# A change to a kernel

A Trainium2 kernel in raw Bass. Each change is traced through the code before it is run; then its result is given, and at the end why.

## The inputs

From the reference program:

~~~python
kernel_name = 'mk_flamingo_gated_d1_seqx_r8_8a0301'
~~~

The reference program's inputs, by name, type and shape:

~~~text
x: float32 [128, 64, 128]
ctx_1024: float32 [128, 64, 128]
g_xattn: float32 [1]
g_ffn: float32 [1]
L0_xattn_W_q: float32 [128, 128]
L0_xattn_b_q: float32 [128]
L0_xattn_W_k: float32 [128, 128]
L0_xattn_b_k: float32 [128]
L0_xattn_W_v: float32 [128, 128]
L0_xattn_b_v: float32 [128]
L0_xattn_W_o: float32 [128, 128]
L0_xattn_b_o: float32 [128]
L0_ffn_w_red: float32 [128, 16]
L0_ffn_wg: float32 [8, 16]
L0_ffn_W1: float32 [8, 128, 256]
L0_ffn_b1: float32 [8, 256]
L0_ffn_W2: float32 [8, 256, 128]
L0_ffn_b2: float32 [8, 128]
~~~

## The kernel

This version passes the check below. Parts that the changes do not touch are left out, as marked.

~~~python
from contextlib import ExitStack
import concourse.bass as bass
from concourse import mybir
ALU = mybir.AluOpType
ACT = mybir.ActivationFunctionType
F32 = mybir.dt.float32
BF16 = mybir.dt.bfloat16
U32 = mybir.dt.uint32
I32 = mybir.dt.int32
AX_X = mybir.AxisListType.X
P = 128
D = 128
H = 16
DK = D // H
S = 64
B = 128
N = B * S
UNIT = P
CU = 4
CT = CU * UNIT
NC_ = N // CT
NU = N // UNIT
GH = 8
G = H // GH
HR = P // GH
CJ = 4
EPS = 1e-5
ISC = float(DK) ** -0.5
NE = 8
GD = 16
HID = 256
HH = HID // P
NT = N // P + NE
RW = D + 4
R_RSTD, R_MEAN, R_GATE, R_ID = D, D + 1, D + 2, D + 3
NB = 8
def gated_block(nc, x, ctx_in, g_xattn, g_ffn, W_q, b_q, W_k, b_k, W_v, b_v, W_o, b_o, w_red, wg, W1, b1, W2, b2, out):
    es = ExitStack()
    with es:
        def sb(name, shape, dt=F32):
            return es.enter_context(nc.sbuf_tensor(name, shape, dt))
        def pb(name, shape, dt=F32):
            return es.enter_context(nc.psum_tensor(name, shape, dt))
        def sem(name):
            return es.enter_context(nc.semaphore(name))
        x_t = x.rearrange("(t two) s d -> (two s) t d", two=2)
        c_t = ctx_in.rearrange("(t two) s d -> (two s) t d", two=2)
        out_rows = out.rearrange("b s d -> (b s) d")
        records = nc.dram_tensor("records", [NT * P, RW], F32, kind="Internal").ap()
        ident = sb("ident", [P, P])
# ... lines 51 to 54 left out
        hmask = sb("hmask", [P, GH])
        one = sb("one", [1, 1])
        bv = sb("bv", [P, D])
        bo = sb("bo", [P, D])
        tgbo = sb("tgbo", [P, D])
        gx = sb("gx", [P, 1])
        tg = sb("tg", [P, 1])
        ksum = sb("ksum", [P, 32])
        mhalf = sb("mhalf", [P, CU])
        tri = sb("tri", [P, P], BF16)
        ones = sb("ones", [P, P], BF16)
        rank = sb("rank", [P, NE])
        tile_no = sb("tile_no", [P, NT])
        tile_i = sb("tile_i", [P, NT], I32)
        token = sb("token", [P, NU], I32)
        blank = sb("blank", [P, RW])
        tgf = sb("tgf", [P, 1])
        gf = sb("gf", [P, 1])
        wred = sb("wred", [P, GD])
        wredT = sb("wredT", [GD, P])
# ... lines 75 to 77 left out
        wgT = sb("wgT", [GD, NE])
        nrm = sb("nrm", [NE, 4])
        wc = sb("wc", [P, NE])
        b1s = sb("b1s", [NE * HH, P])
        b1c = sb("b1c", [P, NE, HH])
        eid = sb("eid", [P, NT], I32)
        pos = sb("pos", [P, NU], U32)
        XR = sb("XR", [P, NU, RW])
        X = XR[:, :, 0:D]
        XC = [sb(f"XC{i}", [P, CU, D]) for i in range(2)]
        C = [sb(f"C{i}", [P, CU, D]) for i in range(2)]
        st = sb("st", [P, CU, 6])
        mv = sb("mv", [P, CU, 2])
        ve = sb("ve", [P, CU])
        rstd = sb("rstd", [P, CU])
        shift = sb("shift", [P, CU])
        xn = sb("xn", [P, CU, D])
        xT = sb("xT", [P, CT])
        cT = sb("cT", [P, CT])
# ... lines 97 to 102 left out
        V = [sb(f"V{i}", [P, CU, H, 32]) for i in range(2)]
        mx = sb("mx", [P, CU, G, GH, HR])
        PT = [sb(f"PT{i}", [P, H, S]) for i in range(2)]
        rec = sb("rec", [P, CJ * S])
        OT = [sb(f"OT{i}", [P, CJ, S]) for i in range(2)]
        lg, ex, ky, ta = (V[0][:, i].rearrange("p h r -> p (h r)").rearrange("p (u e) -> p u e", e=NE) for i in range(CU))
        tb, pf, tot, cmpb = (V[1][:, i].rearrange("p h r -> p (h r)").rearrange("p (u e) -> p u e", e=NE) for i in range(CU))
        wq, wk = (PT[0][:, 2 * i:2 * i + 2, :].rearrange("p h q -> p (h q)") for i in range(2))
        brow = PT[1][0:1, 0:2 * P // 32, :].rearrange("p h q -> p (h q)").rearrange("p (i g h r) -> p i g h r", i=2, g=G, h=GH)
        small = PT[0][:, :, :].rearrange("p h q -> p (h q)")
        gT = [xT, cT]
        kd0 = Kd[0][:, :, :, :].rearrange("p g h t -> p (g h t)").bitcast(F32)
        kd1 = Kd[1][:, :, :, :].rearrange("p g h t -> p (g h t)").bitcast(F32)
        w1 = kd0[:, 0:NE * HID].rearrange("p (e h) -> p e h", e=NE)
# ... lines 117 to 120 left out
        at = RW * NB
# ... lines 122 to 130 left out
        s2p = [pb(f"s2p{i}", [P, 512]) for i in range(2)]
        s1p = [pb(f"s1p{i}", [P, 512]) for i in range(2)]
        pvp = pb("pvp", [P, 512])
        m0 = pb("m0", [P, 512])
        m1 = pb("m1", [P, 512])
# ... lines 136 to 138 left out
        x_in = [sem(f"x_in{i}") for i in range(2)]
# ... lines 140 to 153 left out
        xb_ok = sem("xb_ok")
# ... lines 155 to 162 left out
        k_sb = sem("k_sb")
# ... lines 164 to 167 left out
        mx_ok = sem("mx_ok")
        mT_ps = sem("mT_ps")
        s2_ps = sem("s2_ps")
        pt_ok = sem("pt_ok")
        pv_ps = sem("pv_ps")
        rec_ok = sem("rec_ok")
        ot_ok = sem("ot_ok")
        o_ps = sem("o_ps")
        x1_ok = sem("x1_ok")
# ... lines 177 to 182 left out
        wgT_ok = sem("wgT_ok")
# ... lines 184 to 186 left out
        gs1 = sem("gs1")
        g_stat = sem("g_stat")
        g_rstd = sem("g_rstd")
        g_xn = sem("g_xn")
        g_pay = sem("g_pay")
        g_tr = sem("g_tr")
        g_xT = sem("g_xT")
        g_lg = sem("g_lg")
        g_lgv = sem("g_lgv")
        diff_ok = sem("diff_ok")
        ex_ok = sem("ex_ok")
# ... lines 198 to 213 left out
        scat = [sem(f"scat{i}") for i in range(NB)]
        NW = 5 + 2 * CJ + 3 + 4
        def steps(eng, step):
            for s in range(4):
                step(s, s % 2, s < NC_, s >= 1, s >= 2)
            with eng.Fori(2, NC_ // 2 - 1, 1) as i:
                for p in range(2):
                    step(2 * i + p, p, True, True, True)
            for s in range(NC_ - 2, NC_ + 2):
                step(s, s % 2, s < NC_, s < NC_ + 1, True)
        def settle(eng):
            eng.sem_inc(passed, 1)
        def kd_count(s, p):
            return 256 * ((s + 1) // 2) if isinstance(s, int) else 128 * (s + p)
        def pairs(eng, step):
            for p in range(2):
                step(p, p)
            with eng.Fori(1, NC_ // 2, 1) as i:
                for p in range(2):
                    step(2 * i + p, p)
        def tiles(eng, step):
            for k in range(NB):
                step(k, k, min(k, 2), True)
            with eng.Fori(1, NT // NB, 1) as i:
                for q in range(NB):
                    step(NB * i + q, q, 2, True)
            for k in range(NT, NT + 2):
                step(k, k % NB, 3 if k > NT else 2, False)
        block = es.enter_context(nc.Block())
        @block.sync
        def _(sp):
# ... lines 245 to 256 left out
            sp.dma_start(gx[:, :], g_xattn.rearrange("(o n) -> o n", o=1).to_broadcast([P, 1])).then_inc(w_in, 16)
            sp.dma_start(gf[:, :], g_ffn.rearrange("(o n) -> o n", o=1).to_broadcast([P, 1])).then_inc(w_in, 16)
            sp.dma_start(wred[:, :], w_red).then_inc(w_in, 16)
            sp.dma_start(wgs[:, :], wg).then_inc(w_in, 16)
            sp.dma_start(b1s[:, :], b1.rearrange("e (m p) -> (e m) p", m=HH)).then_inc(w_in, 16)
            for c in range(2):
                sp.dma_start(XC[c][:, :, :], x_t[:, CU * c:CU * c + CU]).then_inc(x_in[c], 16)
                sp.dma_start(C[c][:, :, :], c_t[:, CU * c:CU * c + CU]).then_inc(c_in[c], 16)
            def step(s, p, proj, peak, attend):
                if not isinstance(s, int) or s + 2 < NC_:
                    sp.wait_ge(cT_ps, s + 1)
                    cu = bass.ds(CU * (s + 2), CU)
                    sp.wait_ge(xb_ok, s + 1)
                    sp.dma_start(XC[p][:, :, :], x_t[:, cu]).then_inc(x_in[p], 16)
                    sp.dma_start(C[p][:, :, :], c_t[:, cu]).then_inc(c_in[p], 16)
                if proj:
                    if isinstance(s, int) and s == 0:
                        sp.wait_ge(memset_done, 2)
                    if not isinstance(s, int) or s >= 2:
                        sp.wait_ge(s1_ps, 2 * CU * (s - 1))
                    sp.wait_ge(kb_ok, 2 * s + 2)
                    for g in range(G):
                        for h in range(GH):
                            r = slice(HR * h, HR * h + DK)
                            sp.dma_start(Kd[p][r, g, h, :], kb[r, g, :]).then_inc(kd_in[p], 16)
            steps(sp, step)
            sp.wait_ge(s1_ps, 2 * NU)
            sp.dma_start(w1[:, :, :], W1.rearrange("e c h -> c e h")).then_inc(we_in, 16)
            for e in range(NE):
                sp.dma_start(w2[:, e], W2.rearrange("e (m p) c -> e p m c", m=HH)[e]).then_inc(we_in, 16)
            sp.dma_start(kd1[:, 0:NE * D],
                         b2.rearrange("(o e) c -> o (e c)", o=1).to_broadcast([P, NE * D])).then_inc(we_in, 16)
            sp.wait_ge(rec_out, 16 * NU)
            sp.wait_ge(g_lgv, NC_)
            def load(i, q):
                if not isinstance(i, int):
                    sp.wait_ge(scat[q], (i - q) * (16 // NB))
                sp.dma_start(rr[q], records[bass.ds(P * i, P), :]).then_inc(r_in[q], 16)
# ... lines 295 to 302 left out
        def _(pool):
# ... lines 304 to 347 left out
            def norm(c, p):
                pool.wait_ge(stats, c + 1)
                nc.gpsimd.tensor_tensor(rstd[:, :], ve[:, :], mhalf[:, :], ALU.pow).then_inc(rstd_ok, 1)
                pool.wait_ge(rstd_ok, c + 1)
                if not isinstance(c, int) or c >= 1:
                    pool.wait_ge(xT_ps, c)
                settle(pool)
                for u in range(CU):
                    i = nc.gpsimd.tensor_scalar(xn[:, u, :], XC[p][:, u, :],
                                                mv[:, u, 0:1], rstd[:, u:u + 1], ALU.subtract, ALU.mult)
                i.then_inc(xn_ok, 1)
                for u in range(CU):
                    i = nc.gpsimd.tensor_tensor(X[:, bass.ds(CU * c + u, 1), :].rearrange("p o d -> p (o d)"),
                                                XC[p][:, u, :], tgbo[:, :], ALU.add)
                i.then_inc(xb_ok, 1)
            pairs(pool, norm)
            def gate_norm(c, p):
                pool.wait_ge(g_stat, c + 1)
                nc.gpsimd.tensor_tensor(rstd[:, :], ve[:, :], mhalf[:, :], ALU.pow).then_inc(g_rstd, 1)
                pool.wait_ge(g_rstd, c + 1)
                nc.gpsimd.tensor_tensor(shift[:, :], mv[:, :, 0], rstd[:, :], ALU.mult)
                nc.gpsimd.tensor_copy(XR[:, bass.ds(CU * c, CU), R_MEAN], mv[:, :, 0])
                nc.gpsimd.tensor_copy(XR[:, bass.ds(CU * c, CU), R_RSTD], rstd[:, :]).then_inc(g_pay, 1)
                pool.wait_ge(g_pay, 2 * c + 1)
                settle(pool)
                nc.gpsimd.tensor_scalar(shift[:, :], shift[:, :], -1.0, None, ALU.mult).then_inc(g_pay, 1)
            pairs(pool, gate_norm)
            pool.wait_ge(fill_ok, 16)
            pool.wait_ge(pos_ok, 1)
            pool.wait_ge(gate_ok, 1)
            for u in range(NU):
                nc.gpsimd.indirect_dma_start(out=records, out_offset=bass.IndirectOffsetOnAxis(ap=pos[:, u:u + 1], axis=0),
                                             in_=XR[:, u, :], in_offset=None).then_inc(rec_out, 16)
            def scatter(i, q):
                pool.wait_ge(f_out, i + 1)
                settle(pool)
                nc.gpsimd.indirect_dma_start(
                    out=out_rows, out_offset=bass.IndirectOffsetOnAxis(ap=rr[q][:, R_ID:R_ID + 1].bitcast(U32), axis=0),
                    in_=fo[q], in_offset=None, bounds_check=N - 1, oob_is_err=False).then_inc(scat[q], 16)
            def tstep(k, q, head, tail):
                if head >= 2:
                    scatter(k - 2, (q + NB - 2) % NB)
            tiles(pool, tstep)
        @block.scalar
        def _(act):
# ... lines 393 to 399 left out
            def exp(s, u):
                c = s - 2
                for g in range(G):
                    act.wait_ge(s2_ps, 2 * CU * c + 2 * u + g + 1)
                    if u < 2:
                        if not isinstance(s, int) or s >= 3:
                            act.wait_ge(pv_ps, CU * c + u - 1)
                    else:
                        act.wait_ge(pv_ps, CU * c + u - 1)
                    nc.scalar.activation(PT[u % 2][:, GH * g:GH * g + GH, :], s2p[g][:, :].rearrange("p (h q) -> p h q", h=GH),
                                         ACT.Exp).then_inc(pt_ok, 1)
            def step(s, p, proj, peak, attend):
                if proj:
                    act.wait_ge(xT_ps, s + 1)
                    nc.scalar.activation(xT[:, :], m0[:, :], ACT.Copy).then_inc(xT_sb, 1)
                    act.wait_ge(cT_ps, s + 1)
                    nc.scalar.activation(cT[:, :], m1[:, :], ACT.Copy).then_inc(cT_sb, 1)
                if attend:
                    exp(s, 0)
                if proj:
                    if not isinstance(s, int) or s >= 1:
                        act.wait_ge(kd_in[1 - p], kd_count(s, p))
                    for g, m in enumerate((m0, m1)):
                        act.wait_ge(k_ps, 2 * s + g + 1)
                        nc.scalar.activation(kb[:, g, :], m[:, :], ACT.Identity, bias=b16[:, 1, g:g + 1]).then_inc(kb_ok, 1)
                if attend:
                    for u in range(1, CU):
                        exp(s, u)
                if proj:
                    for g, m in enumerate((m0, m1)):
                        nc.scalar.activation(kT[p][:, g, :], m[:, :], ACT.Identity, bias=b16[:, 1, g:g + 1]).then_inc(k_sb, 1)
                if peak:
                    if isinstance(s, int) and s == 1:
                        act.wait_ge(hm_ok, 3)
                    act.wait_ge(qm_ok, 2 * s)
                    for h in range(GH):
                        a = nc.scalar.activation(Qd[1 - p][:, 1, h, :], Q16[1 - p][:, 1, :], ACT.Copy, scale=hmask[:, h:h + 1])
                    a.then_inc(qd_a, 1)
                if proj:
                    for g, m in enumerate(s1p):
                        act.wait_ge(q_ps, 2 * s + g + 1)
                        nc.scalar.activation(Q16[p][:, g, :], m[:, :], ACT.Identity, bias=b16[:, 0, g:g + 1],
                                             scale=ISC).then_inc(q_sb, 1)
            steps(act, step)
            def gate_xn(c, p):
                act.wait_ge(g_pay, 2 * c + 2)
                if not isinstance(c, int) or c >= 1:
                    act.wait_ge(g_tr, c)
                for u in range(CU):
                    i = nc.scalar.activation(xn[:, u, :], X[:, bass.ds(CU * c + u, 1), :].rearrange("p o d -> p (o d)"),
                                             ACT.Identity, bias=shift[:, u:u + 1], scale=rstd[:, u:u + 1])
                i.then_inc(g_xn, 1)
            def gate_copy(c, p):
                gate_xn(c, p)
                act.wait_ge(g_tr, c + 1)
                if not isinstance(c, int) or c >= 2:
                    act.wait_ge(g_lg, c - 1)
                nc.scalar.activation(gT[p][:, :], s2p[p][:, :], ACT.Copy).then_inc(g_xT, 1)
            pairs(act, gate_copy)
            act.wait_ge(diff_ok, 1)
            nc.scalar.activation(ex, lg, ACT.Exp).then_inc(ex_ok, 1)
            act.wait_ge(eid_ok, 1)
            def tstep(k, q, head, tail):
                if head >= 1 and (tail or k == NT):
                    i, p = k - 1, 1 - q % 2
                    e = act.value_load(eid[0:1, bass.ds(i, 1)], min_val=0, max_val=NE - 1)
                    act.wait_ge(f_h, i + 1)
                    if not isinstance(i, int) or i >= 2:
                        act.wait_ge(f_o, i - 1)
                    for m in range(HH):
                        a = nc.scalar.activation(fh[p][:, m, :], s1p[p][:, P * m:P * m + P], ACT.Gelu,
                                                 bias=b1c[:, bass.ds(e, 1), m])
                    a.then_inc(f_g, 1)
            tiles(act, tstep)
        @block.vector
        def _(dve):
# ... lines 476 to 484 left out
            def stat(c, p):
                dve.wait_ge(x_in[p], 16 * (c // 2) + 16 if isinstance(c, int) else 8 * (c - p) + 16)
                if not isinstance(c, int) or c >= 1:
                    dve.wait_ge(xn_ok, c)
                for u in range(CU):
                    i = nc.vector.bn_stats(st[:, u, :], XC[p][:, u, :])
                i.then_inc(stat_step, 1)
                dve.wait_ge(stat_step, 2 * c + 1)
                settle(dve)
                for u in range(CU):
                    i = nc.vector.bn_aggr(mv[:, u, :], st[:, u, :])
                i.then_inc(stat_step, 1)
                dve.wait_ge(stat_step, 2 * c + 2)
                nc.vector.tensor_scalar_add(ve[:, :], mv[:, :, 1], EPS).then_inc(stats, 1)
            def peak_of(s, u):
                for g in range(G):
                    dve.wait_ge(s1_ps, 2 * CU * (s - 1) + 2 * u + g + 1)
                    if u == 0 and g == 0 and (not isinstance(s, int) or s >= 2):
                        dve.wait_ge(mT_ps, 2 * s - 2)
                    nc.vector.tensor_reduce(mx[:, u, g, :, DK], s1p[g][:, :].rearrange("p (h k) -> p h k", h=GH),
                                            AX_X, ALU.max).then_inc(mx_ok, 1)
            def norm_of(s, u):
                n = CU * (s - 2) + u
                dve.wait_ge(pv_ps, n + 1)
                nc.vector.reciprocal(rec[:, :], pvp[:, CJ * S:2 * CJ * S]).then_inc(rec_ok, 1)
                dve.wait_ge(rec_ok, n + 1)
                if u >= 2 or not isinstance(s, int) or s >= 3:
                    dve.wait_ge(o_ps, n - 1)
                nc.vector.tensor_tensor(OT[u % 2][:, :, :].rearrange("p g q -> p (g q)"), pvp[:, 0:CJ * S], rec[:, :],
                                        ALU.mult).then_inc(ot_ok, 1)
            def x1_of(s, u):
                n = CU * (s - 2) + u
                dve.wait_ge(o_ps, n + 1)
                dve.wait_ge(xb_ok, s - 1)
                xu = X[:, bass.ds(n, 1), :].rearrange("p o d -> p (o d)")
                nc.vector.scalar_tensor_tensor(out=xu, in0=m2[:, 0:D], scalar=tg[:, 0:1], in1=xu,
                                               op0=ALU.mult, op1=ALU.add).then_inc(x1_ok, 1)
            vc = [0]
            def link(i):
                vc[0] += 1
                i.then_inc(chain, 1)
                dve.wait_ge(chain, vc[0])
            nc.vector.memset(nrm[:, 3:4], 0.5)
            link(nc.vector.tensor_tensor(wg2[:, :], wgs[:, :], wgs[:, :], ALU.mult))
            nc.vector.tensor_reduce(nrm[:, 0:1], wg2[:, :], AX_X, ALU.add).then_inc(nrm_ok, 1)
            dve.wait_ge(nrm_ok, 2)
            link(nc.vector.tensor_scalar_max(nrm[:, 2:3], nrm[:, 1:2], 1e-4))
            link(nc.vector.reciprocal(nrm[:, 0:1], nrm[:, 2:3]))
            nc.vector.tensor_scalar(wgn[:, :], wgs[:, :], nrm[:, 0:1], None, ALU.mult).then_inc(wgn_ok, 1)
            dve.wait_ge(setup_t, 2)
            nc.vector.tensor_copy(b1c[:, :, :].rearrange("p e m -> p (e m)"), s1p[0][:, 0:NE * HH])
            nc.vector.tensor_copy(wredT[:, :], m1[0:GD, 0:P]).then_inc(wgT_ok, 1)
            dve.wait_ge(setup_t, 3)
            nc.vector.tensor_copy(wgT[:, :], m2[0:GD, 0:NE]).then_inc(wgT_ok, 1)
            dve.wait_ge(setup_t, 4)
            nc.vector.tensor_copy(wc[:, :], pvp[:, 0:NE]).then_inc(wc_ok, 1)
            stat(0, 0)
            def step(s, p, proj, peak, attend):
                if peak:
                    peak_of(s, 0)
                if attend:
                    norm_of(s, 0)
                if peak:
                    peak_of(s, 1)
                if attend:
                    norm_of(s, 1)
                    x1_of(s, 0)
                if peak:
                    peak_of(s, 2)
                    peak_of(s, 3)
                if proj and (not isinstance(s, int) or s + 1 < NC_):
                    stat(s + 1, 1 - p)
                if attend:
                    norm_of(s, 2)
                    x1_of(s, 1)
                if peak:
                    for g, m in enumerate(s1p):
                        dve.wait_ge(mT_ps, 2 * (s - 1) + g + 1)
                        nc.vector.tensor_tensor(Q16[1 - p][:, g, :], Q16[1 - p][:, g, :], m[:, :],
                                                ALU.subtract).then_inc(qm_ok, 1)
                    dve.wait_ge(qm_ok, 2 * s - 1)
                    if isinstance(s, int) and s == 1:
                        dve.wait_ge(hm_ok, 3)
                    for h in range(GH):
                        i = nc.vector.tensor_scalar(Qd[1 - p][:, 0, h, :], Q16[1 - p][:, 0, :], hmask[:, h:h + 1], None, ALU.mult)
                    i.then_inc(qd_v, 1)
                if attend:
                    norm_of(s, 3)
                    x1_of(s, 2)
                if proj:
                    for g in range(G):
                        dve.wait_ge(q_sb, 2 * s + g + 1)
                        i = nc.vector.tensor_copy(qb[:, g, :], Q16[p][:, g, :])
                    i.then_inc(qb_ok, 1)
                if attend:
                    x1_of(s, 3)
                if proj:
                    dve.wait_ge(v_ps, s + 1)
                    if isinstance(s, int) and s < 2:
                        dve.wait_ge(setup_p, 2)
                    for b in range(2):
                        r = slice(S * b, S * b + S)
                        i = nc.vector.tensor_tensor(
                            V[p][r, :, :, HR * b:HR * b + DK],
                            m0[r, :].rearrange("p (u h d) -> p u h d", u=CU, h=H),
                            bv[r, :].rearrange("p (o h d) -> p o h d", o=1, h=H).to_broadcast([S, CU, H, DK]), ALU.add)
                    i.then_inc(v_sb, 1)
            steps(dve, step)
            def gate_stat(c, p):
                if not isinstance(c, int) or c >= 1:
                    dve.wait_ge(g_xn, c)
                else:
                    dve.wait_ge(x1_ok, NU)
                for u in range(CU):
                    i = nc.vector.bn_stats(st[:, u, :], X[:, bass.ds(CU * c + u, 1), :].rearrange("p o d -> p (o d)"))
                i.then_inc(gs1, 1)
                dve.wait_ge(gs1, 2 * c + 1)
                settle(dve)
                for u in range(CU):
                    i = nc.vector.bn_aggr(mv[:, u, :], st[:, u, :])
                i.then_inc(gs1, 1)
                dve.wait_ge(gs1, 2 * c + 2)
                nc.vector.tensor_scalar_add(ve[:, :], mv[:, :, 1], EPS).then_inc(g_stat, 1)
            def gate_keep(c, p):
                dve.wait_ge(g_lg, c + 1)
                nc.vector.tensor_copy(lg[:, bass.ds(CU * c, CU), :],
                                      s1p[p][:, 0:CU * NE].rearrange("p (u e) -> p u e", e=NE)).then_inc(g_lgv, 1)
            def gate(c, p):
                gate_stat(c, p)
                if not isinstance(c, int) or c >= 1:
                    gate_keep(c - 1, 1 - p)
            pairs(dve, gate)
            gate_keep(NC_ - 1, 1)
            dve.wait_ge(g_lgv, NC_)
            def col(a, n=1):
                return small[:, a * NU:a * NU + n * NU]
            def wide(ap):
                return ap.rearrange("p (u o) -> p u o", o=1).to_broadcast([P, NU, NE])
            def per_expert(ap):
                return ap.rearrange("p (o e) -> p o e", o=1).to_broadcast([P, NU, NE])
            link(nc.vector.tensor_reduce(col(0), lg, AX_X, ALU.max))
            nc.vector.tensor_tensor(lg, lg, wide(col(0)), ALU.subtract).then_inc(diff_ok, 1)
            dve.wait_ge(ex_ok, 1)
            nc.vector.tensor_reduce(col(1), ex, AX_X, ALU.add)
            link(nc.vector.tensor_reduce(col(2), ex, AX_X, ALU.max))
            link(nc.vector.reciprocal(col(3), col(1)))
            link(nc.vector.tensor_tensor(col(4), col(2), col(3), ALU.mult))
            dve.wait_ge(setup_a, 4)
            nc.vector.tensor_scalar(XR[:, :, R_GATE], col(4), tgf[:, 0:1], None, ALU.mult).then_inc(gate_ok, 1)
            link(nc.vector.tensor_tensor(ky, ex, wide(col(2)), ALU.is_equal))
            link(nc.vector.tensor_tensor(ky, ky, per_expert(rank[:, :]), ALU.mult))
# ... lines 636 to 671 left out
            def ft_norm(i, q):
                p = q % 2
                if isinstance(i, int):
                    dve.wait_ge(r_in[q], 16 * (i // NB) + 16)
                else:
                    dve.wait_ge(r_in[q], (i - q) * (16 // NB) + 16)
                if not isinstance(i, int) or i >= 2:
                    dve.wait_ge(f_tr, i - 1)
                nc.vector.tensor_scalar(fx[p], rr[q][:, 0:D], rr[q][:, R_MEAN:R_MEAN + 1], rr[q][:, R_RSTD:R_RSTD + 1],
                                        ALU.subtract, ALU.mult).then_inc(f_xn, 1)
            def ft_copy(i, q):
                p = q % 2
                dve.wait_ge(f_tr, i + 1)
                if not isinstance(i, int) or i >= 2:
                    dve.wait_ge(f_h, i - 1)
                nc.vector.tensor_copy(fxT[p], s2p[p][:, 0:P]).then_inc(f_xT, 1)
            def stage(i, q):
                p = q % 2
                e = dve.value_load(eid[0:1, bass.ds(i, 1)], min_val=0, max_val=NE - 1)
                if not isinstance(i, int) or i >= 2:
                    dve.wait_ge(f_h, i - 1)
                nc.vector.tensor_copy(w1s[p], w1[:, bass.ds(e, 1), :].rearrange("p o h -> p (o h)")).then_inc(f_w, 1)
            def ft_out(i, q):
                p = q % 2
                e = dve.value_load(eid[0:1, bass.ds(i, 1)], min_val=0, max_val=NE - 1)
                dve.wait_ge(f_o, i + 1)
                nc.vector.tensor_tensor(ft[p], (m0, m1)[p][:, 0:D], b2r[:, bass.ds(e, 1), :].rearrange("p o c -> p (o c)"),
                                        ALU.add).then_inc(f_t, 1)
                dve.wait_ge(f_t, i + 1)
                if not isinstance(i, int) or i >= NB:
                    dve.wait_ge(scat[q], (i - q) * (16 // NB))
                nc.vector.scalar_tensor_tensor(out=fo[q], in0=ft[p], scalar=rr[q][:, R_GATE:R_GATE + 1],
                                               in1=rr[q][:, 0:D], op0=ALU.mult, op1=ALU.add).then_inc(f_out, 1)
# ... lines 705 to 725 left out
        def _(pe):
# ... lines 727 to 741 left out
            def scores2(s, u, p):
                for g in range(G):
                    n = 2 * CU * (s - 2) + 2 * u + g
                    if u or not isinstance(s, int) or s >= 3:
                        pe.wait_ge(pt_ok, n - 1)
                    if u == 0:
                        pe.wait_ge(qd_a if g else qd_v, s - 1)
                    for b in range(2):
                        t = slice(UNIT * u + S * b, UNIT * u + S * b + S)
                        i = nc.tensor.matmul(s2p[g][S * b:S * b + S, :].rearrange("p (h q) -> p h q", h=GH),
                                             kT[p][:, g, t], Qd[p][:, g, :, t], start=True, stop=True)
                    i.then_inc(s2_ps, 1)
            def scores1(s, u, p):
                for g in range(G):
                    n = 2 * CU * (s - 1) + 2 * u + g
                    if u or not isinstance(s, int) or s >= 2:
                        pe.wait_ge(mx_ok, n - 1)
                    for b in range(2):
                        t = slice(UNIT * u + S * b, UNIT * u + S * b + S)
                        i = nc.tensor.matmul(s1p[g][S * b:S * b + S, :].rearrange("p (h q) -> p h q", h=GH),
                                             qb[:, g, t], Kd[p][:, g, :, t], start=True, stop=True)
                    i.then_inc(s1_ps, 1)
            def values(s, u, p):
                n = CU * (s - 2) + u
                pe.wait_ge(pt_ok, 2 * n + 2)
                if u == 0:
                    pe.wait_ge(v_sb, s - 1)
                if u or not isinstance(s, int) or s >= 3:
                    pe.wait_ge(ot_ok, n)
                for j in range(CJ):
                    nc.tensor.matmul(pvp[32 * j:32 * j + 32, CJ * S:2 * CJ * S], ksum[:, :],
# ... lines 773 to 779 left out
            def project_out(s, u):
                n = CU * (s - 2) + u
                pe.wait_ge(ot_ok, n + 1)
                if u or not isinstance(s, int) or s > 2:
                    pe.wait_ge(x1_ok, n)
                for g in range(4):
                    for b in range(2):
                        i = nc.tensor.matmul(m2[S * b:S * b + S, 0:D], OT[u % 2][:, g, :], wo[:, b, g, :],
                                             start=(g == 0), stop=(g == 3), skip_group_check=True)
                i.then_inc(o_ps, 1)
            def step(s, p, proj, peak, attend):
                if proj:
                    pe.wait_ge(xn_ok, s + 1)
                    if not isinstance(s, int) or s >= 1:
# ... lines 794 to 840 left out
                if proj:
                    for g, m in enumerate(s1p):
                        if peak:
                            pe.wait_ge(qm_ok, 2 * (s - 1) + g + 1)
                        nc.tensor.matmul(m[:, :], w16[:, 0, g].rearrange("p h r -> p (h r)"), xT[:, :], start=True,
                                         stop=True).then_inc(q_ps, 1)
                if attend:
                    project_out(s, 2)
                if proj:
                    pe.wait_ge(k_sb, 2 * s + 2)
                    for u in range(CU):
                        i = nc.tensor.matmul(m0[:, D * u:D * u + D], cT[:, UNIT * u:UNIT * u + UNIT], wv[:, :],
                                             start=(u == 0), stop=(u == CU - 1), skip_group_check=True)
                    i.then_inc(v_ps, 1)
                if attend:
                    project_out(s, 3)
            steps(pe, step)
            def gate_logits(c, p):
                pe.wait_ge(g_xT, c + 1)
                if isinstance(c, int) and c < 2:
                    pe.wait_ge(mx_ok, 2 * NU)
                else:
                    pe.wait_ge(g_lgv, c - 1)
                for u in range(CU):
                    i = nc.tensor.matmul(s1p[p][:, NE * u:NE * u + NE], gT[p][:, UNIT * u:UNIT * u + UNIT], wc[:, :],
                                         start=(u == 0), stop=(u == CU - 1), skip_group_check=True)
                i.then_inc(g_lg, 1)
            def gate_tr(c, p):
                pe.wait_ge(g_xn, c + 1)
                if isinstance(c, int) and c < 2:
                    pe.wait_ge(pt_ok, 2 * NU)
                else:
                    pe.wait_ge(g_xT, c - 1)
                for u in range(CU):
                    i = nc.tensor.transpose(s2p[p][:, UNIT * u:UNIT * u + UNIT], xn[:, u, :], ident[:, :])
                i.then_inc(g_tr, 1)
                if not isinstance(c, int) or c >= 1:
                    gate_logits(c - 1, 1 - p)
            pairs(pe, gate_tr)
            gate_logits(NC_ - 1, 1)
            pe.wait_ge(oh_ok, 1)
            nc.tensor.matmul(m0[:, :], tri[:, :], oh[:, :, :].rearrange("p u e -> p (u e)"), start=True, stop=True).then_inc(cnt_ps, 1)
            nc.tensor.matmul(m1[:, :], ones[:, :], oh[:, :, :].rearrange("p u e -> p (u e)"), start=True, stop=True).then_inc(cnt_ps, 1)
            pe.wait_ge(eid_ok, 1)
            pe.wait_ge(we_in, 16 * (2 + NE))
            def tstep(k, q, head, tail):
                p = q % 2
                if tail:
                    pe.wait_ge(f_xn, k + 1)
                    if not isinstance(k, int) or k >= 2:
                        pe.wait_ge(f_xT, k - 1)
                    nc.tensor.transpose(s2p[p][:, 0:P], fx[p], ident[:, :]).then_inc(f_tr, 1)
                if head >= 1 and (tail or k == NT):
                    i, r = k - 1, 1 - p
                    pe.wait_ge(f_xT, i + 1)
                    pe.wait_ge(f_w, i + 1)
                    if not isinstance(i, int) or i >= 2:
                        pe.wait_ge(f_g, i - 1)
                    for m in range(HH):
                        j = nc.tensor.matmul(s1p[r][:, P * m:P * m + P], w1s[r][:, P * m:P * m + P], fxT[r],
                                             start=(m == 0), stop=(m == HH - 1), skip_group_check=True)
                    j.then_inc(f_h, 1)
                if head >= 2:
                    i = k - 2
                    e = pe.value_load(eid[0:1, bass.ds(i, 1)], min_val=0, max_val=NE - 1)
                    pe.wait_ge(f_g, i + 1)
                    if not isinstance(i, int) or i >= 2:
                        pe.wait_ge(f_t, i - 1)
                    for m in range(HH):
                        j = nc.tensor.matmul((m0, m1)[p][:, 0:D], fh[p][:, m, :],
                                             w2[:, bass.ds(e, 1), m, :].rearrange("p o c -> p (o c)"),
                                             start=(m == 0), stop=(m == HH - 1))
                    j.then_inc(f_o, 1)
            tiles(pe, tstep)
_INS = ["x", "ctx_1024", "g_xattn", "g_ffn", "L0_xattn_W_q", "L0_xattn_b_q", "L0_xattn_W_k", "L0_xattn_b_k",
        "L0_xattn_W_v", "L0_xattn_b_v", "L0_xattn_W_o", "L0_xattn_b_o", "L0_ffn_w_red", "L0_ffn_wg",
        "L0_ffn_W1", "L0_ffn_b1", "L0_ffn_W2", "L0_ffn_b2"]
def kernel(**inputs):
# ... lines 919 to 924 left out
    for name in _INS:
        a = _np.ascontiguousarray(inputs[name])
        arrays[f"in_{name}"] = a
        args.append(nc.dram_tensor(f"in_{name}", a.shape, _mybir.dt.from_np(a.dtype), kind="ExternalInput").ap())
    args.append(nc.dram_tensor("out_0", (B, S, D), F32, kind="ExternalOutput").ap())
# ... lines 930 to 933 left out
~~~

## The check

Each version is built for the chip and then run in the instruction-level simulator with its race detector on. The run must end, and the outputs must be finite and agree with the reference within bounds. A version can fail by a data race, a semaphore race, a deadlock, NaN or inf, wrong values, a read of memory that it has not written, or a refusal by the build. The simulator fills memory that was never written with NaN and refuses most reads of bytes that still belong to an earlier tile. The race detector takes semaphore waits and drains, with what follows from them, as order. Queue order serves between TensorE's matmuls and transposes, except in the row-tile case below; on another engine it does not order a compute instruction's write after an earlier compute instruction's read, whatever the distance. It also counts as data races, when nothing orders them, two engines on one PSUM bank and 32-partition quadrant, reads included; two matmuls from different row tiles of one tiling mode into one bank and quadrant; and two Pool instructions in which different Q7 cores both read or both write the same 16 partitions, the cores being counted from each operand's start partition. A wait on an engine's compute instruction covers its earlier compute instructions. Most reads of SBUF or PSUM bytes last written under another tensor's name are refused, padding included.

## Change 1, to the kernel above

~~~diff
--- before.py
+++ after.py
@@ -55,7 +55,6 @@
         hmask = sb("hmask", [P, GH])
         one = sb("one", [1, 1])
         bv = sb("bv", [P, D])
-        bo = sb("bo", [P, D])
         tgbo = sb("tgbo", [P, D])
         gx = sb("gx", [P, 1])
         tg = sb("tg", [P, 1])
@@ -65,8 +64,6 @@
         ones = sb("ones", [P, P], BF16)
         rank = sb("rank", [P, NE])
         tile_no = sb("tile_no", [P, NT])
-        tile_i = sb("tile_i", [P, NT], I32)
-        token = sb("token", [P, NU], I32)
         blank = sb("blank", [P, RW])
         tgf = sb("tgf", [P, 1])
         gf = sb("gf", [P, 1])
@@ -78,7 +75,6 @@
         wgT = sb("wgT", [GD, NE])
         nrm = sb("nrm", [NE, 4])
         wc = sb("wc", [P, NE])
-        b1s = sb("b1s", [NE * HH, P])
         b1c = sb("b1c", [P, NE, HH])
         eid = sb("eid", [P, NT], I32)
         pos = sb("pos", [P, NU], U32)
@@ -90,7 +86,12 @@
         mv = sb("mv", [P, CU, 2])
         ve = sb("ve", [P, CU])
         rstd = sb("rstd", [P, CU])
-        shift = sb("shift", [P, CU])
+        gst = sb("gst", [P, CU, 6])
+        gmv = sb("gmv", [P, CU, 2])
+        gve = sb("gve", [P, CU])
+        grstd = sb("grstd", [P, CU])
+        wmean = sb("wmean", [GD, 2])
+        lg = sb("lg", [P, NU, NE])
         xn = sb("xn", [P, CU, D])
         xT = sb("xT", [P, CT])
         cT = sb("cT", [P, CT])
@@ -105,12 +106,13 @@
         PT = [sb(f"PT{i}", [P, H, S]) for i in range(2)]
         rec = sb("rec", [P, CJ * S])
         OT = [sb(f"OT{i}", [P, CJ, S]) for i in range(2)]
-        lg, ex, ky, ta = (V[0][:, i].rearrange("p h r -> p (h r)").rearrange("p (u e) -> p u e", e=NE) for i in range(CU))
+        ex, ky, ta, _ = (V[0][:, i].rearrange("p h r -> p (h r)").rearrange("p (u e) -> p u e", e=NE) for i in range(CU))
         tb, pf, tot, cmpb = (V[1][:, i].rearrange("p h r -> p (h r)").rearrange("p (u e) -> p u e", e=NE) for i in range(CU))
-        wq, wk = (PT[0][:, 2 * i:2 * i + 2, :].rearrange("p h q -> p (h q)") for i in range(2))
+        wq, wk, bo, b1s = (PT[0][:, 2 * i:2 * i + 2, :].rearrange("p h q -> p (h q)") for i in range(4))
+        b1s = b1s[0:NE * HH, :]
+        tile_i, token = eid, pos[:, :].bitcast(I32)
         brow = PT[1][0:1, 0:2 * P // 32, :].rearrange("p h q -> p (h q)").rearrange("p (i g h r) -> p i g h r", i=2, g=G, h=GH)
         small = PT[0][:, :, :].rearrange("p h q -> p (h q)")
-        gT = [xT, cT]
         kd0 = Kd[0][:, :, :, :].rearrange("p g h t -> p (g h t)").bitcast(F32)
         kd1 = Kd[1][:, :, :, :].rearrange("p g h t -> p (g h t)").bitcast(F32)
         w1 = kd0[:, 0:NE * HID].rearrange("p (e h) -> p e h", e=NE)
@@ -188,6 +190,7 @@
         g_stat = sem("g_stat")
         g_rstd = sem("g_rstd")
         g_xn = sem("g_xn")
+        g_cp = sem("g_cp")
         g_pay = sem("g_pay")
         g_tr = sem("g_tr")
         g_xT = sem("g_xT")
@@ -214,23 +217,19 @@
         scat = [sem(f"scat{i}") for i in range(NB)]
         NW = 5 + 2 * CJ + 3 + 4
         def steps(eng, step):
+            def at(s):
+                step(s, s % 2, s < NC_, 1 <= s <= NC_, 2 <= s <= NC_ + 1, s >= 3)
             for s in range(4):
-                step(s, s % 2, s < NC_, s >= 1, s >= 2)
+                at(s)
             with eng.Fori(2, NC_ // 2 - 1, 1) as i:
                 for p in range(2):
-                    step(2 * i + p, p, True, True, True)
-            for s in range(NC_ - 2, NC_ + 2):
-                step(s, s % 2, s < NC_, s < NC_ + 1, True)
+                    step(2 * i + p, p, True, True, True, True)
+            for s in range(NC_ - 2, NC_ + 3):
+                at(s)
         def settle(eng):
             eng.sem_inc(passed, 1)
         def kd_count(s, p):
             return 256 * ((s + 1) // 2) if isinstance(s, int) else 128 * (s + p)
-        def pairs(eng, step):
-            for p in range(2):
-                step(p, p)
-            with eng.Fori(1, NC_ // 2, 1) as i:
-                for p in range(2):
-                    step(2 * i + p, p)
         def tiles(eng, step):
             for k in range(NB):
                 step(k, k, min(k, 2), True)
@@ -262,12 +261,10 @@
             for c in range(2):
                 sp.dma_start(XC[c][:, :, :], x_t[:, CU * c:CU * c + CU]).then_inc(x_in[c], 16)
                 sp.dma_start(C[c][:, :, :], c_t[:, CU * c:CU * c + CU]).then_inc(c_in[c], 16)
-            def step(s, p, proj, peak, attend):
+            def step(s, p, proj, peak, attend, gate):
                 if not isinstance(s, int) or s + 2 < NC_:
                     sp.wait_ge(cT_ps, s + 1)
                     cu = bass.ds(CU * (s + 2), CU)
-                    sp.wait_ge(xb_ok, s + 1)
-                    sp.dma_start(XC[p][:, :, :], x_t[:, cu]).then_inc(x_in[p], 16)
                     sp.dma_start(C[p][:, :, :], c_t[:, cu]).then_inc(c_in[p], 16)
                 if proj:
                     if isinstance(s, int) and s == 0:
@@ -279,6 +276,12 @@
                         for h in range(GH):
                             r = slice(HR * h, HR * h + DK)
                             sp.dma_start(Kd[p][r, g, h, :], kb[r, g, :]).then_inc(kd_in[p], 16)
+                if not isinstance(s, int) or s + 2 < NC_:
+                    if gate:
+                        sp.wait_ge(g_tr, s - 2)
+                    else:
+                        sp.wait_ge(xb_ok, s + 1)
+                    sp.dma_start(XC[p][:, :, :], x_t[:, cu]).then_inc(x_in[p], 16)
             steps(sp, step)
             sp.wait_ge(s1_ps, 2 * NU)
             sp.dma_start(w1[:, :, :], W1.rearrange("e c h -> c e h")).then_inc(we_in, 16)
@@ -360,18 +363,27 @@
                     i = nc.gpsimd.tensor_tensor(X[:, bass.ds(CU * c + u, 1), :].rearrange("p o d -> p (o d)"),
                                                 XC[p][:, u, :], tgbo[:, :], ALU.add)
                 i.then_inc(xb_ok, 1)
-            pairs(pool, norm)
-            def gate_norm(c, p):
+            norm(0, 0)
+            def gate_norm(c):
                 pool.wait_ge(g_stat, c + 1)
-                nc.gpsimd.tensor_tensor(rstd[:, :], ve[:, :], mhalf[:, :], ALU.pow).then_inc(g_rstd, 1)
+                nc.gpsimd.tensor_tensor(grstd[:, :], gve[:, :], mhalf[:, :], ALU.pow).then_inc(g_rstd, 1)
                 pool.wait_ge(g_rstd, c + 1)
-                nc.gpsimd.tensor_tensor(shift[:, :], mv[:, :, 0], rstd[:, :], ALU.mult)
-                nc.gpsimd.tensor_copy(XR[:, bass.ds(CU * c, CU), R_MEAN], mv[:, :, 0])
-                nc.gpsimd.tensor_copy(XR[:, bass.ds(CU * c, CU), R_RSTD], rstd[:, :]).then_inc(g_pay, 1)
-                pool.wait_ge(g_pay, 2 * c + 1)
                 settle(pool)
-                nc.gpsimd.tensor_scalar(shift[:, :], shift[:, :], -1.0, None, ALU.mult).then_inc(g_pay, 1)
-            pairs(pool, gate_norm)
+                nc.gpsimd.tensor_copy(XR[:, bass.ds(CU * c, CU), R_MEAN], gmv[:, :, 0])
+                nc.gpsimd.tensor_copy(XR[:, bass.ds(CU * c, CU), R_RSTD], grstd[:, :]).then_inc(g_pay, 1)
+            def step(s, p, proj, peak, attend, gate):
+                if gate:
+                    if proj:
+                        pool.wait_ge(xb_ok, s + 1)
+                    else:
+                        pool.wait_ge(g_tr, s - 4)
+                    pool.wait_ge(x1_ok, CU * (s - 2))
+                    settle(pool)
+                    nc.gpsimd.tensor_copy(XC[p][:, :, :], X[:, bass.ds(CU * (s - 3), CU), :]).then_inc(g_cp, 1)
+                    gate_norm(s - 3)
+                if proj and (not isinstance(s, int) or s + 1 < NC_):
+                    norm(s + 1, 1 - p)
+            steps(pool, step)
             pool.wait_ge(fill_ok, 16)
             pool.wait_ge(pos_ok, 1)
             pool.wait_ge(gate_ok, 1)
@@ -408,9 +420,11 @@
                         act.wait_ge(pv_ps, CU * c + u - 1)
                     nc.scalar.activation(PT[u % 2][:, GH * g:GH * g + GH, :], s2p[g][:, :].rearrange("p (h q) -> p h q", h=GH),
                                          ACT.Exp).then_inc(pt_ok, 1)
-            def step(s, p, proj, peak, attend):
+            def step(s, p, proj, peak, attend, gate):
                 if proj:
                     act.wait_ge(xT_ps, s + 1)
+                    if not isinstance(s, int) or s >= 4:
+                        act.wait_ge(g_lg, s - 3)
                     nc.scalar.activation(xT[:, :], m0[:, :], ACT.Copy).then_inc(xT_sb, 1)
                     act.wait_ge(cT_ps, s + 1)
                     nc.scalar.activation(cT[:, :], m1[:, :], ACT.Copy).then_inc(cT_sb, 1)
@@ -440,24 +454,12 @@
                         act.wait_ge(q_ps, 2 * s + g + 1)
                         nc.scalar.activation(Q16[p][:, g, :], m[:, :], ACT.Identity, bias=b16[:, 0, g:g + 1],
                                              scale=ISC).then_inc(q_sb, 1)
+                if gate:
+                    act.wait_ge(g_tr, s - 2)
+                    nc.scalar.activation(xT[:, :], m1[:, :], ACT.Copy).then_inc(g_xT, 1)
             steps(act, step)
-            def gate_xn(c, p):
-                act.wait_ge(g_pay, 2 * c + 2)
-                if not isinstance(c, int) or c >= 1:
-                    act.wait_ge(g_tr, c)
-                for u in range(CU):
-                    i = nc.scalar.activation(xn[:, u, :], X[:, bass.ds(CU * c + u, 1), :].rearrange("p o d -> p (o d)"),
-                                             ACT.Identity, bias=shift[:, u:u + 1], scale=rstd[:, u:u + 1])
-                i.then_inc(g_xn, 1)
-            def gate_copy(c, p):
-                gate_xn(c, p)
-                act.wait_ge(g_tr, c + 1)
-                if not isinstance(c, int) or c >= 2:
-                    act.wait_ge(g_lg, c - 1)
-                nc.scalar.activation(gT[p][:, :], s2p[p][:, :], ACT.Copy).then_inc(g_xT, 1)
-            pairs(act, gate_copy)
             act.wait_ge(diff_ok, 1)
-            nc.scalar.activation(ex, lg, ACT.Exp).then_inc(ex_ok, 1)
+            nc.scalar.activation(ex, lg[:, :, :], ACT.Exp).then_inc(ex_ok, 1)
             act.wait_ge(eid_ok, 1)
             def tstep(k, q, head, tail):
                 if head >= 1 and (tail or k == NT):
@@ -533,17 +535,43 @@
             nc.vector.tensor_scalar(wgn[:, :], wgs[:, :], nrm[:, 0:1], None, ALU.mult).then_inc(wgn_ok, 1)
             dve.wait_ge(setup_t, 2)
             nc.vector.tensor_copy(b1c[:, :, :].rearrange("p e m -> p (e m)"), s1p[0][:, 0:NE * HH])
-            nc.vector.tensor_copy(wredT[:, :], m1[0:GD, 0:P]).then_inc(wgT_ok, 1)
+            link(nc.vector.tensor_copy(wredT[:, :], m1[0:GD, 0:P]))
+            link(nc.vector.tensor_reduce(wmean[:, 0:1], wredT[:, :], AX_X, ALU.add))
+            link(nc.vector.tensor_scalar_mul(wmean[:, 1:2], wmean[:, 0:1], 1.0 / D))
+            nc.vector.tensor_scalar(wredT[:, :], wredT[:, :], wmean[:, 1:2], None, ALU.subtract).then_inc(wgT_ok, 1)
             dve.wait_ge(setup_t, 3)
             nc.vector.tensor_copy(wgT[:, :], m2[0:GD, 0:NE]).then_inc(wgT_ok, 1)
             dve.wait_ge(setup_t, 4)
             nc.vector.tensor_copy(wc[:, :], pvp[:, 0:NE]).then_inc(wc_ok, 1)
+            def gate_stat(c):
+                dve.wait_ge(x1_ok, CU * c + CU)
+                if not isinstance(c, int) or c >= 1:
+                    dve.wait_ge(g_pay, c)
+                settle(dve)
+                for u in range(CU):
+                    i = nc.vector.bn_stats(gst[:, u, :], X[:, bass.ds(CU * c + u, 1), :].rearrange("p o d -> p (o d)"))
+                i.then_inc(gs1, 1)
+                dve.wait_ge(gs1, 2 * c + 1)
+                settle(dve)
+                for u in range(CU):
+                    i = nc.vector.bn_aggr(gmv[:, u, :], gst[:, u, :])
+                i.then_inc(gs1, 1)
+                dve.wait_ge(gs1, 2 * c + 2)
+                nc.vector.tensor_scalar_add(gve[:, :], gmv[:, :, 1], EPS).then_inc(g_stat, 1)
+            def gate_keep(c):
+                dve.wait_ge(g_lg, c + 1)
+                dve.wait_ge(g_pay, c + 1)
+                cu = bass.ds(CU * c, CU)
+                nc.vector.tensor_tensor(lg[:, cu, :], pvp[:, 0:CU * NE].rearrange("p (u e) -> p u e", e=NE),
+                                        XR[:, cu, R_RSTD:R_RSTD + 1].to_broadcast([P, CU, NE]), ALU.mult).then_inc(g_lgv, 1)
             stat(0, 0)
-            def step(s, p, proj, peak, attend):
+            def step(s, p, proj, peak, attend, gate):
                 if peak:
                     peak_of(s, 0)
                 if attend:
                     norm_of(s, 0)
+                if gate:
+                    gate_stat(s - 3)
                 if peak:
                     peak_of(s, 1)
                 if attend:
@@ -589,32 +617,9 @@
                             m0[r, :].rearrange("p (u h d) -> p u h d", u=CU, h=H),
                             bv[r, :].rearrange("p (o h d) -> p o h d", o=1, h=H).to_broadcast([S, CU, H, DK]), ALU.add)
                     i.then_inc(v_sb, 1)
+                if gate:
+                    gate_keep(s - 3)
             steps(dve, step)
-            def gate_stat(c, p):
-                if not isinstance(c, int) or c >= 1:
-                    dve.wait_ge(g_xn, c)
-                else:
-                    dve.wait_ge(x1_ok, NU)
-                for u in range(CU):
-                    i = nc.vector.bn_stats(st[:, u, :], X[:, bass.ds(CU * c + u, 1), :].rearrange("p o d -> p (o d)"))
-                i.then_inc(gs1, 1)
-                dve.wait_ge(gs1, 2 * c + 1)
-                settle(dve)
-                for u in range(CU):
-                    i = nc.vector.bn_aggr(mv[:, u, :], st[:, u, :])
-                i.then_inc(gs1, 1)
-                dve.wait_ge(gs1, 2 * c + 2)
-                nc.vector.tensor_scalar_add(ve[:, :], mv[:, :, 1], EPS).then_inc(g_stat, 1)
-            def gate_keep(c, p):
-                dve.wait_ge(g_lg, c + 1)
-                nc.vector.tensor_copy(lg[:, bass.ds(CU * c, CU), :],
-                                      s1p[p][:, 0:CU * NE].rearrange("p (u e) -> p u e", e=NE)).then_inc(g_lgv, 1)
-            def gate(c, p):
-                gate_stat(c, p)
-                if not isinstance(c, int) or c >= 1:
-                    gate_keep(c - 1, 1 - p)
-            pairs(dve, gate)
-            gate_keep(NC_ - 1, 1)
             dve.wait_ge(g_lgv, NC_)
             def col(a, n=1):
                 return small[:, a * NU:a * NU + n * NU]
@@ -622,8 +627,8 @@
                 return ap.rearrange("p (u o) -> p u o", o=1).to_broadcast([P, NU, NE])
             def per_expert(ap):
                 return ap.rearrange("p (o e) -> p o e", o=1).to_broadcast([P, NU, NE])
-            link(nc.vector.tensor_reduce(col(0), lg, AX_X, ALU.max))
-            nc.vector.tensor_tensor(lg, lg, wide(col(0)), ALU.subtract).then_inc(diff_ok, 1)
+            link(nc.vector.tensor_reduce(col(0), lg[:, :, :], AX_X, ALU.max))
+            nc.vector.tensor_tensor(lg[:, :, :], lg[:, :, :], wide(col(0)), ALU.subtract).then_inc(diff_ok, 1)
             dve.wait_ge(ex_ok, 1)
             nc.vector.tensor_reduce(col(1), ex, AX_X, ALU.add)
             link(nc.vector.tensor_reduce(col(2), ex, AX_X, ALU.max))
@@ -766,6 +771,8 @@
                 pe.wait_ge(pt_ok, 2 * n + 2)
                 if u == 0:
                     pe.wait_ge(v_sb, s - 1)
+                    if not isinstance(s, int) or s >= 4:
+                        pe.wait_ge(g_lgv, s - 3)
                 if u or not isinstance(s, int) or s >= 3:
                     pe.wait_ge(ot_ok, n)
                 for j in range(CJ):
@@ -787,7 +794,7 @@
                         i = nc.tensor.matmul(m2[S * b:S * b + S, 0:D], OT[u % 2][:, g, :], wo[:, b, g, :],
                                              start=(g == 0), stop=(g == 3), skip_group_check=True)
                 i.then_inc(o_ps, 1)
-            def step(s, p, proj, peak, attend):
+            def step(s, p, proj, peak, attend, gate):
                 if proj:
                     pe.wait_ge(xn_ok, s + 1)
                     if not isinstance(s, int) or s >= 1:
@@ -844,6 +851,13 @@
                             pe.wait_ge(qm_ok, 2 * (s - 1) + g + 1)
                         nc.tensor.matmul(m[:, :], w16[:, 0, g].rearrange("p h r -> p (h r)"), xT[:, :], start=True,
                                          stop=True).then_inc(q_ps, 1)
+                if gate:
+                    if proj:
+                        pe.wait_ge(k_sb, 2 * s + 2)
+                    pe.wait_ge(g_cp, s - 2)
+                    for u in range(CU):
+                        i = nc.tensor.transpose(m1[:, UNIT * u:UNIT * u + UNIT], XC[p][:, u, :], ident[:, :])
+                    i.then_inc(g_tr, 1)
                 if attend:
                     project_out(s, 2)
                 if proj:
@@ -854,30 +868,17 @@
                     i.then_inc(v_ps, 1)
                 if attend:
                     project_out(s, 3)
+                if gate:
+                    pe.wait_ge(g_xT, s - 2)
+                    if attend:
+                        pe.wait_ge(ot_ok, CU * (s - 1))
+                    elif s > NC_ + 2:
+                        pe.wait_ge(g_lgv, s - 3)
+                    for u in range(CU):
+                        i = nc.tensor.matmul(pvp[:, NE * u:NE * u + NE], xT[:, UNIT * u:UNIT * u + UNIT], wc[:, :],
+                                             start=True, stop=True, skip_group_check=True)
+                    i.then_inc(g_lg, 1)
             steps(pe, step)
-            def gate_logits(c, p):
-                pe.wait_ge(g_xT, c + 1)
-                if isinstance(c, int) and c < 2:
-                    pe.wait_ge(mx_ok, 2 * NU)
-                else:
-                    pe.wait_ge(g_lgv, c - 1)
-                for u in range(CU):
-                    i = nc.tensor.matmul(s1p[p][:, NE * u:NE * u + NE], gT[p][:, UNIT * u:UNIT * u + UNIT], wc[:, :],
-                                         start=(u == 0), stop=(u == CU - 1), skip_group_check=True)
-                i.then_inc(g_lg, 1)
-            def gate_tr(c, p):
-                pe.wait_ge(g_xn, c + 1)
-                if isinstance(c, int) and c < 2:
-                    pe.wait_ge(pt_ok, 2 * NU)
-                else:
-                    pe.wait_ge(g_xT, c - 1)
-                for u in range(CU):
-                    i = nc.tensor.transpose(s2p[p][:, UNIT * u:UNIT * u + UNIT], xn[:, u, :], ident[:, :])
-                i.then_inc(g_tr, 1)
-                if not isinstance(c, int) or c >= 1:
-                    gate_logits(c - 1, 1 - p)
-            pairs(pe, gate_tr)
-            gate_logits(NC_ - 1, 1)
             pe.wait_ge(oh_ok, 1)
             nc.tensor.matmul(m0[:, :], tri[:, :], oh[:, :, :].rearrange("p u e -> p (u e)"), start=True, stop=True).then_inc(cnt_ps, 1)
             nc.tensor.matmul(m1[:, :], ones[:, :], oh[:, :, :].rearrange("p u e -> p (u e)"), start=True, stop=True).then_inc(cnt_ps, 1)
~~~

### Trace

1. Hunks in order.
- Buffers: `bo`, `b1s`, `tile_i`, `token` become views of PT0, eid and pos. `shift` goes. `gst`, `gmv`, `gve`, `grstd`, `wmean`, `lg` are new; `ex, ky, ta` shift one slot in V0.
- Semaphore `g_cp` is new.
- `steps` gets a `gate` flag and one more trip; `pairs` goes.
- SP: XC load moves to the step's end and waits `g_tr` or `xb_ok`.
- Pool: the norm loop is folded into `step`; it copies X to XC[p] and runs `gate_norm(s-3)`.
- Act: xT waits `g_lg`; m1 is copied to xT.
- DVE: wredT is centred; `gate_stat` and `gate_keep` are folded in, the latter reading pvp.
- PE: `values` waits `g_lgv`; transposes go XC[p] to m1, logits go to pvp.

2. Trips. NC_ = 16, NU = 64. `range(4)` gives s = 0..3, the Fori i = 2..6 gives s = 4..13, the tail gives s = 14..18. Gate runs at s = 3..18 on chunks 0..15. At s = 16 proj is off; at 17 peak is off, attend on; at 18 only gate is on.

3. Setup views. `bo` is PT0 heads 4:6 and `b1s` heads 6:8, rows 0:16, each 128 wide, disjoint from wq (0:2) and wk (2:4). PT0 is next written by `exp(2, 0)`, after `s2_ps`, which follows the PE setup work. The lines that read bo, token and tile_i are left out (setup, values of their waits), so those cannot be checked further.

4. Centring. wredT copy, reduce and scaling each go through `link`, then the in-place subtract increments `wgT_ok`. Each read follows a wait on its writer, and the count is still 1 then 2. Each row of wredT sums to zero, so the columns of wc do as well, and x·wc equals (x-mean)·wc; `gate_keep` multiplies by rstd. The values agree up to rounding.

5. Could the pool copy destroy a live XC? At s = 3, XC[1] holds chunk 3. `norm(3)` ran in pool step 2 and incremented `xb_ok` to 4; step 3 waits `xb_ok` 4. The DVE's stat reads precede `stats`, which norm waited on. `x1_ok` 4 makes chunk 0 final. At s = 18, XC[0] last held chunk 13's rows at s = 16, read by PE before `g_tr` = 14; the pool waits `g_tr` s-4 = 14. Closed.

6. Could the XC reload come too early? SP at s = 3 waits `g_tr` 1, which is that step's transpose of XC[1]; chunk 5 then lands. At s = 13 it waits `g_tr` 11 and loads chunk 15, the last. For s < 3, `xb_ok` s+1 serves. Closed by `sp.wait_ge(g_tr, s - 2)`.

7. Is there a cycle? PE step s needs `g_cp` s-2, which needs `x1_ok` 4(s-2), given in DVE step s-1. PE's early `k_sb` 2s+2 needs exp(s,3), which needs scores2 and values(s,1). The q matmuls already wait on `qm_ok`, which follows `norm_of(s,2)`, so values(s,2) precedes them; where scores2(s,3) stands is left out (PE step, order). DVE `gate_keep(s-3)` waits `g_lg` s-2, the end of PE step s, and `g_pay` s-2, which needs `g_stat` s-2 from earlier in the same DVE step. No cycle shows.

8. xT and m1. Act writes gate xT after `g_tr` s-2; the q matmuls that read xT precede it on PE. The next projection xT write at step s waits `g_lg` s-3, given by step s-1. At 17 and 18 the gate xT write waits `g_tr` 15 and 16, which follow the earlier logits on PE. m1 is transposed into after `k_sb`, and reused only after PE has waited `g_xT`. Both close.

9. gst, gmv, gve, grstd. `gate_stat(c)` waits `g_pay` c, incremented by the pool's last reader of gmv and grstd. gve is read by the pow before it. Closed.

10. pvp, ordinary trips. At s = 3 PE waits `ot_ok` 8, so `norm_of(3,3)` has read pvp, then writes columns 0:32. DVE reads them in `gate_keep(0)`, giving `g_lgv` 1. `values(4, 0)` waits `g_lgv` 1. At s = 17, `values(17,0)` waits `g_lgv` 14, so `gate_keep(13)` is done, and the logits of chunk 14 follow `ot_ok` 64. Each matmul has `start=True` and nothing accumulates, so the clearing of a zero region, as the Trainium skill's PSUM page describes it, costs nothing.

11. pvp at s = 18. Attend is off, so neither `values` nor the `ot_ok` branch runs. The other branch is `elif s > NC_ + 2: pe.wait_ge(g_lgv, s - 3)`; NC_ + 2 is 18 and 18 > 18 is false. No trip ever takes it. Does something else order `gate_keep(14)`'s read of pvp[:, 0:32] before PE's logits of chunk 15?
- PE waits `g_cp` 16. The pool gave it after `x1_ok` 64 and `g_tr` 14, and after `gate_norm(14)` with `g_stat` 15. On DVE, `x1_of(17,3)` and `gate_stat(14)` both come before `gate_keep(14)`.
- PE waits `g_xT` 16, which Act gives after `g_tr` 16, from PE itself.
- `g_stat` 16 would follow `gate_keep(14)` on DVE, but the pool waits on it only after incrementing `g_cp`.
- `g_lgv` 15 is waited on by nobody in that step; the left-out PE lines were passing code unaware of the gate, under a step whose three older flags are all false.
So a VectorE read and a TensorE write of the same pvp columns, all four quadrants, are unordered. The Trainium skill's PSUM page says two engines on one bank and quadrant need a semaphore between them.

12. Remaining places. ex in V0 slot 0 is written after `diff_ok`, past the last V read on PE. `small` in PT0 is written after `g_lgv` 16, which follows the last PE reads. `lg[:, cu, :]` with one PSUM and one SBUF input is legal on VectorE, and the pool ops touch no PSUM.

13. Weighing. The single finding is the missing order at s = 18, last trip: `gate_keep(14)` against the logits of chunk 15. In time the read probably ends first, since copy, transpose and Act copy intervene, so values would likely be right; with neither a wait nor a drain that orders the two, the detector should still report it. Forecast: a data race on pvp.

Verdict before the run: it fails with a data race (chance of passing: 4 in 100).

### Result

The version failed with a data race.

~~~text
PsumBankConflict: PSUM bank conflict (core 0): PE WRITE(pvp) and the earlier DVE READ(pvp) both use PSUM bank 4, partitions 0-31, and nothing orders them: the earlier instruction is DVE instruction #857 and engine PE is only synchronized with DVE instructions through #856.
Prior Instruction I-3074 : DVE TensorTensor wait:S[g_pay]>=15 out=[dt.float32@lg_set+448:[[512, 128], [1, 32]]] in=[dt.float32@pvp_set:[[512, 128], [1, 32]], dt.float32@XR_set+7520:[[8448, 128], [132, 4], [0, 8]]] op=AluOpType.mult  update:S[g_lgv]++1
Current Instruction I-6234 :  PE Matmult wait:S[g_xT]>=16 out=[dt.float32@pvp_set:[[512, 128], [1, 8]]] in=[dt.float32@wc_set:[[8, 128], [1, 8]], dt.float32@xT_set:[[512, 128], [1, 128]]] start_tensor_calc=True stop_tensor_calc=True tile_size=(128, 128) tile_position=(0, 0) 
~~~

## Trying a fix

Step 11 found this. DVE instruction #857, reading pvp under `g_pay` >= 15, is `gate_keep(14)`; the PE Matmult under `g_xT` >= 16 is chunk 15's logits at s = 18. The never-taken `elif` must become `else`, supplying `g_lgv` 15 before that write.

~~~diff
--- before.py
+++ after.py
@@ -873,5 +873,5 @@
                     if attend:
                         pe.wait_ge(ot_ok, CU * (s - 1))
-                    elif s > NC_ + 2:
+                    else:
                         pe.wait_ge(g_lgv, s - 3)
                     for u in range(CU):
~~~

At s = 18 the PE now waits `g_lgv` 15, raised by the very read in the message. That read needs only `g_lg` 15 and `g_pay` 15, both of which precede chunk 15's logits, so no cycle arises. Trips 3 to 17 take the `attend` branch and stay as they were. The risk left is a second fault in the routing and expert phases, whose views partly rest on left-out lines; a pass is likely. Chance of passing: 88 in 100.

The patched version passed the check.

The pass confirms that `g_lgv` 15 orders the last trip's write after the read, and that the new wait closes no cycle; the patched version was not run on a chip. It cures the fault and adds one PE wait, at s = 18 only. It gives up no part of the change and no safe overlap. The pass also found no second fault behind the first. The printed code shows no other place to mend.

## Why change 1 failed

The rule that decides is in the check and on the Trainium skill's PSUM page: two engines on one bank and quadrant need an order between them.

Before the change the gate logits alternated between the two `s1p` buffers. `gate_logits` waited `g_lgv` c - 1 from chunk 2 on, so the read of the same buffer two chunks earlier was always done.

On a chip nothing enforces the order, and an overlap would be a real collision. Whether the two ever meet is not run.

The trace in hindsight. The forecast was right, by the real cause. Step 11 decided it: it evaluated the guard at s = 18, then followed the semaphores that PE waits on and found no path to `g_lgv` 15.

The counts in steps 2, 5, 6, 8 and 10 recompute.

Step 3 left the readers of `bo`, `token` and `tile_i` open, and step 7 the place of `scores2(s,3)`. The patched version passed, so the check finds no fault in either. Step 13's remark that the read probably ends first is an estimate, not run.

To carry over. When a per-chunk phase is folded into a software pipeline with an extra drain trip, evaluate every guard at that last trip's real number. Where a wait is skipped because an older stage is off, check that another wait, or an order that follows from one, still puts the previous trip's access by another engine to the same PSUM bank and quadrant before the new one.
